# A change to a kernel

A Trainium2 kernel in raw Bass. Each change is traced through the code before it is run; then its result is given, and at the end why.

## The inputs

The reference program's inputs, by name, type and shape:

~~~text
x: float32 [2, 256, 64, 64]
L0_conv_gn_scale: float32 [256]
L0_conv_gn_bias: float32 [256]
L0_conv_w_qkv: float32 [768, 256]
L0_conv_b_qkv: float32 [768]
L0_conv_w_proj: float32 [256, 256]
L0_conv_b_proj: float32 [256]
L1_conv_bn1_g: float32 [256]
L1_conv_bn1_b: float32 [256]
L1_conv_qkv_dw: float32 [256, 1, 3, 3]
L1_conv_qkv_pw: float32 [768, 256]
L1_conv_rel_table: float32 [961, 8]
L1_conv_nq_g: float32 [8, 32]
L1_conv_nq_b: float32 [8, 32]
L1_conv_nk_g: float32 [8, 32]
L1_conv_nk_b: float32 [8, 32]
L1_conv_out_dw: float32 [256, 1, 3, 3]
L1_conv_out_pw: float32 [256, 256]
L1_conv_bn2_g: float32 [256]
L1_conv_bn2_b: float32 [256]
L1_conv_mlp_w: float32 [256, 256]
L2_conv_Wq: float32 [128, 256]
L2_conv_bq: float32 [128]
L2_conv_Wk: float32 [128, 256]
L2_conv_bk: float32 [128]
L2_conv_Wv: float32 [128, 256]
L2_conv_bv: float32 [128]
L2_conv_Wcat: float32 [1, 256]
L2_conv_Wexp: float32 [256, 128]
L2_conv_bexp: float32 [256]
L3_conv_gamma: float32 [256]
L3_conv_beta: float32 [256]
~~~

## The kernel

This version passes the check below. Parts that the changes do not touch are left out, as marked.

~~~python
from contextlib import ExitStack
import concourse.bass as bass
from concourse import mybir
F32 = mybir.dt.float32
BF16 = mybir.dt.bfloat16
U32 = mybir.dt.uint32
ALU = mybir.AluOpType
ACT = mybir.ActivationFunctionType
AX = mybir.AxisListType
ds = bass.ds
P = 128
B, C, IMG = 2, 256, 64
HW = IMG * IMG
KT = C // P
TB = 512
NTB = HW // TB
# ... lines 17 to 41 left out
SUM_SLOT, INV_SLOT = 2, 3
PROJ_SLOTS = (5, 7)
# ... lines 44 to 49 stand in the diff
HEADS1, RS = 8, 16
D1 = C // HEADS1
NKEY = RS * RS
JT = NKEY // P
REP = IMG // RS
TABLE = 2 * RS - 1
ROWS = TB // IMG
PAD = IMG + 2
TAPS = [(dy, dx) for dy in range(3) for dx in range(3)]
PE_TAPS = (4, 3)
VAR_ROWS = 64
# ... lines 61 to 77 left out
VEC, NVEC = {}, 0
# ... lines 79 to 81 left out
ARENA_WORDS = 36128
# ... lines 83 to 85 left out
def build(nc, x, w_qkv_t, w_proj_t, vectors, w1_t, w_out_t, mlp_t, k_norm, rel_table, w2_qk, w2_v_t, w2_exp_t, out):
    ctx = ExitStack()
    with ctx:
        def sb(name, shape, dt=F32):
            return ctx.enter_context(nc.sbuf_tensor(name, shape, dt))
        def sem(name):
            return ctx.enter_context(nc.semaphore(name))
        X = sb("X", [P, B, KT, HW])
        vec = sb("vec", [P, NVEC])
        ident = sb("ident", [P, P])
# ... lines 96 to 100 left out
        def col(name, k=0, n=1):
            return vec[:, VEC[name] + k:VEC[name] + k + n]
# ... lines 103 to 122 left out
        late = carver(0, ARENA_WORDS)
# ... lines 124 to 153 left out
        H = late([P, KT, PAD, PAD])
# ... lines 155 to 160 left out
        stats1 = late([P, KT, B, NTB, 6])
        mv1 = late([P, KT, 2])
        bn = late([P, 4, KT])
# ... lines 164 to 185 left out
        def carve(n, *names, **sizes):
            used[0] += n
            part = spare[:, used[0] - n:used[0]]
            return part.rearrange(f"p ({' '.join(names)}) -> p {' '.join(names)}", **sizes) if names else part
        table_words = table[:, :, :].rearrange("p h n -> p (h n)")
        w_mlp = table_words[:, 0:KT * C].rearrange("p (k c) -> p k c", k=KT)
        w2q = table_words[:, KT * C:(KT + 2) * C].rearrange("p (k c) -> p k c", k=2)
        w2v = table_words[:, (KT + 2) * C:(KT + 3) * C].rearrange("p (k c) -> p k c", k=KT)
        w2e = table_words[:, (KT + 3) * C:(KT + 4) * C]
        u_all = carve(KT * P, "k", "c", k=KT)
# ... lines 196 to 213 stand in the diff
        top_f = late([P, KT, 8])
        count = late([P, C])
        pick = carve(KT * C, "k", "c", k=KT)
        pick_t = carve(KT * C, "k", "c", k=KT)
        g3 = late([P, KT, 2, B])
        st3 = late([P, 6, KT, B])
# ... lines 220 to 222 left out
        misc = ctx.enter_context(nc.psum_tensor("misc", [P, TB], F32))
        bank = [st[0][:, 0, :], st[0][:, 1, :], st[1][:, 0, :], st[1][:, 1, :], mx[0][:, :], mx[1][:, :],
# ... lines 225 to 231 stand in the diff
        ch_mean_ready = sem("ch_mean_ready")
        group_mean_ready = sem("group_mean_ready")
# ... lines 234 to 272 left out
        early_stats = sem("early_stats")
# ... lines 274 to 284 left out
        h_ready = sem("h_ready")
        conv_part = sem("conv_part")
        conv_taken = sem("conv_taken")
        conv_step = sem("conv_step")
# ... lines 289 to 311 left out
        x_added = sem("x_added")
        mlp_in = sem("mlp_in")
        mlp_ready = sem("mlp_ready")
        mlp_added = sem("mlp_added")
        l2_a = sem("l2_a")
        l2_b = sem("l2_b")
        mix_a = sem("mix_a")
        mix_b = sem("mix_b")
        gate_ready = sem("gate_ready")
        s_relu_ready = sem("s_relu_ready")
        x3_ready = sem("x3_ready")
        sq3_ready = sem("sq3_ready")
        turned3 = sem("turned3")
        xt_ready = sem("xt_ready")
# ... lines 326 to 331 stand in the diff
        pick_ready = sem("pick_ready")
        pick_turned = sem("pick_turned")
# ... lines 334 to 338 left out
        out_ready = [sem(f"out_ready{k}") for k in range(KT)]
        stored = sem("stored")
# ... lines 341 to 349 left out
        def convs(n, i):
            return (i + n * NTB) * KT
        def dve_steps(n):
            return KT * (len(TAPS) - PE_TAPS[n % 2] - 1)
        def conv_steps(n, i):
            return i * dve_steps(n) + NTB * sum(dve_steps(c) for c in range(n))
        x_t = x.rearrange("b (k p) h w -> b p k (h w)", p=P)
        out_t = out.rearrange("b (k p) h w -> b p k (h w)", p=P)
# ... lines 358 to 368 stand in the diff
                        sp.dma_start(wproj2[half * DH:(half + 1) * DH, :, :],
                                     w_proj_t.rearrange("(h d) o -> d h o", d=DH)).then_inc(weights_loaded, 16)
            def load_weights():
                for dst, src in ((w1, w1_t), (w_out, w_out_t)):
                    sp.dma_start(dst[:, :, :], src.rearrange("(k p) o -> p k o", p=P)).then_inc(weights1_loaded, 16)
                sp.dma_start(k_gb[:, :, :], k_norm).then_inc(weights1_loaded, 16)
            def load_late_weights():
                sp.wait_ge(bias_part, B * KT)
                for dst, src in ((w_mlp, mlp_t), (w2v, w2_v_t)):
                    sp.dma_start(dst[:, :, :], src.rearrange("(k p) o -> p k o", p=P)).then_inc(weights2_loaded, 16)
                sp.dma_start(w2q[:, :, :], w2_qk).then_inc(weights2_loaded, 16)
                sp.dma_start(w2e[:, :], w2_exp_t).then_inc(weights2_loaded, 16)
            def load_table():
                for r in range(P // RS):
                    first = rel_table[:, r * TABLE:r * TABLE + BIAS_RUN]
                    src = bass.AP(first.tensor, first.offset, [[1, RS], [TABLE * TABLE, HEADS1], [1, BIAS_RUN]])
                    sp.dma_start(table[r * RS:(r + 1) * RS, :, 0:BIAS_RUN], src).then_inc(table_loaded, 16)
# ... lines 386 to 394 stand in the diff
            load_late_weights()
            store_out()
        @block.gpsimd
        def _(pool):
# ... lines 399 to 401 left out
            pool.memset(ident[:, :], 0.0).then_inc(pool_chain, 1)
# ... lines 403 to 416 left out
            def later_constants():
                pool.wait_ge(consts_ready, CONSTS)
                for n, name in enumerate(("dw1", "dw2")):
                    for k in range(KT):
                        for t in range(PE_TAPS[n]):
                            pool.tensor_scalar(diag[n][:, k, t, :], ident[:, :], col(name, k * 9 + t), 0.0,
                                               ALU.mult, ALU.add).then_inc(diag_ready, 1)
# ... lines 424 to 432 left out
                for half in range(KT):
# ... lines 434 to 436 left out
                    pool.wait_ge(pool1_chain, 3 + half)
                    pool.affine_select(out=rows, in_=rows, compare_op=ALU.is_ge, fill=0.0, base=D1 - 1,
                                       pattern=[[-1, NTB * P]], channel_multiplier=D1).then_inc(diag_ready, 1)
            pool.sem_inc(pool_sums, POOL_PAIRS)
            pool.sem_inc(pool_total_ready, 1)
            def sums(g):
                for j in range(1, POOL_PAIRS):
                    pool.wait_ge(exp_done, exps(g, j))
                    if j == 1:
                        pool.wait_ge(pool_total_ready, g + 1)
                        pool.tensor_tensor(acc_pool[:, :, :], prob[:, 0, :, :], prob[:, 1, :, :],
                                           ALU.add).then_inc(pool_sums, 2)
                    else:
                        pool.wait_ge(pool_sums, pool_summed(g, j - 1))
                        pool.tensor_tensor(acc_pool[:, :, :], acc_pool[:, :, :], prob[:, j % NBUF, :, :],
                                           ALU.add).then_inc(pool_sums, 1)
                pool.wait_ge(pool_sums, pool_summed(g, POOL_PAIRS - 1))
                pool.tensor_tensor(pool_total[:, :], acc_pool[:, 0, :], acc_pool[:, 1, :],
                                   ALU.add).then_inc(pool_total_ready, 1)
            for b in range(B):
# ... lines 457 to 460 left out
                with pool.Fori(0, NH) as h:
                    hh = h + b * NH
                    pool.wait_ge(y_added, hh * (NTB * KT) + KT)
                    pool.wait_ge(weights_loaded, 16 * 5)
# ... lines 465 to 469 left out
            pool.memset(H[:, :, :, :], 0.0).then_inc(border_ready, 1)
            later_constants()
        @block.scalar
        def _(act):
            def attention_layer():
                def prepare(hh, tail):
# ... lines 476 to 479 left out
                    for i in range(NTB):
                        cols = slice(i * TB, (i + 1) * TB)
                        act.wait_ge(qk_ready, hh * NTB + (i + 1))
                        for dst, half in ((q_hh[q, cols], q), (k_hl[k, cols], k)):
                            act.activation(dst, st[i // 2 % 2][half, i % 2, :], ACT.Identity,
                                           bias=b_head[half, 0:1]).then_inc(hi_done, 1)
# ... lines 486 to 499 left out
                def step(g, tb, tail, turn):
                    for j in range(NPAIR):
# ... lines 502 to 507 left out
                        act.activation(prob[:, j % NBUF, :, :], st[j % 2][:, :, :], ACT.Exp,
                                       scale=SCALE0).then_inc(exp_done, 1)
# ... lines 510 to 520 left out
                act.sem_inc(o_copied, 1)
                for b in range(B):
                    act.wait_ge(group_var_ready, b + 1)
                    act.activation(gn[:, 3, :], misc[:, 4:4 + KT], ACT.Sqrt, bias=eps[:, 0:1]).then_inc(sd_ready, 1)
                    prepare(b * NH, tail=False)
                    with act.Fori(0, NH - 1) as h:
# ... lines 527 to 529 left out
                    copy_out((b + 1) * NH * NTB - 1)
            def later_layers():
# ... lines 532 to 544 stand in the diff
                        n = (b * NTB + i) * KT
                        for m in range(KT):
                            act.wait_ge(q_ready, n + m + 1)
                            q_bank = bank[i % 2 * 2 + m][:, :]
                            act.activation(H[:, m, 1 + i * ROWS:1 + (i + 1) * ROWS, 1:1 + IMG],
                                           q_bank.rearrange("p (r c) -> p r c", c=IMG), ACT.Copy).then_inc(q_kept, 1)
                            if i > 0:
                                act.wait_ge(q_var_part, n - KT + m + 1)
                            act.activation(q_sq[:, m, :], q_bank, ACT.Square).then_inc(q_sq_ready, 1)
# ... lines 554 to 569 left out
                def layer1():
                    act.wait_ge(var1_ready, 1)
                    sqrt_of(bn[:, 0, :], mv1[:, :, 1], 0).then_inc(sd1_ready, 1)
# ... lines 573 to 576 left out
                        keys_and_queries(b)
                        outputs(b)
# ... lines 579 to 617 stand in the diff
            later_layers()
        @block.vector
        def _(dve):
            def attention_layer():
# ... lines 622 to 626 left out
                dve.sem_inc(mx_free, 2)
                dve.sem_inc(dve_sums, DVE_PAIRS)
                dve.sem_inc(y_added, KT)
# ... lines 630 to 632 left out
                dve.memset(k_h1[0:1, :], 1.0)
                link(dve.memset(k_h1[LO_ROW:LO_ROW + 1, :], 1.0))
# ... lines 635 to 644 stand in the diff
                        dve.wait_ge(early_stats, KT * NTB)
                    for k in range(KT):
# ... lines 647 to 655 left out
                    dve.tensor_tensor(gn[:, 4, :], gn[:, 4, :], gn[:, 1, :], ALU.add).then_inc(ch_spread_ready, 1)
# ... lines 657 to 664 left out
                    dve.tensor_tensor(b_v[:, :], misc[:, 16:16 + KT], col("b_v", 0, KT), ALU.add).then_inc(bv_ready, 1)
                    dve.wait_ge(out_bias_ready, b + 1)
                    dve.tensor_tensor(b_out[:, :], misc[:, 24:24 + KT], col("b_proj", 0, KT), ALU.add).then_inc(b_out_ready, 1)
                    dve.wait_ge(b_out_ready, b + 1)
                def prepare(hh, h, tail):
# ... lines 670 to 681 left out
                    for i in range(NTB + LAG):
# ... lines 683 to 685 left out
                        if i < NTB:
                            cols = slice(i * TB, (i + 1) * TB)
                            for dst, half, hi in ((q_lm[k, cols], q, q_hh[q, cols]), (k_hl[q, cols], k, k_hl[k, cols])):
                                dve.wait_ge(hi_done, (hh * NTB + i) * PARTS + 2)
                                dve.scalar_tensor_tensor(dst, st[i // 2 % 2][half, i % 2, :], b_head[half, 0:1], hi,
                                                         ALU.add, ALU.subtract).then_inc(lo_done, 1)
# ... lines 692 to 711 left out
                def pair_sum(g, i):
# ... lines 713 to 716 left out
                    else:
                        dve.wait_ge(dve_sums, dve_summed(g, i - 1))
                        dve.tensor_tensor(acc_dve[:, :, :], acc_dve[:, :, :], prob[:, j % NBUF, :, :],
                                          ALU.add).then_inc(dve_sums, 1)
                def all_sums(g):
                    pair_sum(g, DVE_PAIRS - 1)
                    dve.wait_ge(dve_sums, dve_summed(g, DVE_PAIRS - 1))
                    dve.tensor_tensor(total[:, :], acc_dve[:, 0, :], acc_dve[:, 1, :], ALU.add).then_inc(dve_folded, 1)
                    dve.wait_ge(dve_folded, g + 1)
                    dve.wait_ge(pool_total_ready, g + 2)
                    dve.tensor_tensor(total[:, :], total[:, :], pool_total[:, :], ALU.add).then_inc(total_ready, 1)
# ... lines 728 to 734 left out
                def add_out(g, tb, m, to):
                    dve.wait_ge(proj_ready, g * KT + (m + 1))
                    y = Y[:, m, ds(tb * TB, TB)]
                    dve.tensor_tensor(to[:, m, ds(tb * TB, TB)], misc[:, :], y, ALU.add).then_inc(y_added, 1)
# ... lines 739 to 768 left out
                def next_stats(b):
                    def f(j):
# ... lines 771 to 777 stand in the diff
                                    dve.wait_ge(layer0_done, 1)
                                    dve.bn_stats(first_stats[:, k, j - 1, :], X[:, 0, k, (j - 1) * TB:j * TB])\
                                        .then_inc(early_stats, 1)
                    return f
                for b in range(B):
                    if b == 0:
                        dve.wait_ge(weights_loaded, 16 * 5)
# ... lines 785 to 793 left out
                    dve.sem_inc(layer0_done, 1)
                    dve.wait_ge(layer0_done, b + 1)
            def later_layers():
                chain1 = [0]
                def link1(ins):
                    chain1[0] += 1
                    ins.then_inc(dve1_chain, 1)
                    dve.wait_ge(dve1_chain, chain1[0])
                def batch_stats(g, beta, n):
# ... lines 803 to 813 stand in the diff
                    last.then_inc(var1_ready, 1)
                    dve.wait_ge(var1_ready, n)
                    dve.wait_ge(sd1_ready, n)
                    link1(dve.reciprocal(bn[:, 1, :], bn[:, 0, :]))
                    link1(dve.tensor_tensor(bn[:, 2, :], bn[:, 1, :], col(g, 0, KT), ALU.mult))
                    link1(dve.tensor_tensor(bn[:, 1, :], mv1[:, :, 0], bn[:, 2, :], ALU.mult))
                    dve.tensor_tensor(bn[:, 3, :], col(beta, 0, KT), bn[:, 1, :], ALU.subtract).then_inc(affine1_ready, 1)
# ... lines 821 to 827 left out
                def convolve(n, name, after=None):
                    out_of = Z
                    def blk(i):
                        steps = conv_steps(n, i)
                        first = PE_TAPS[n % 2]
                        for t in range(first, 9):
                            dy, dx = TAPS[t]
                            for k in range(KT):
# ... lines 836 to 838 left out
                                if t == first:
                                    dve.wait_ge(conv_part, convs(n, i) + (k + 1))
# ... lines 841 to 843 left out
                                else:
                                    if t == first + 1:
                                        dve.wait_ge(conv_taken, convs(n, i) + (k + 1 + KT))
                                    else:
                                        dve.wait_ge(conv_step, steps + ((t - first - 2) * KT + k + 1))
                                    dve.scalar_tensor_tensor(dst, src, w, dst, ALU.mult, ALU.add).then_inc(conv_step, 1)
# ... lines 850 to 858 left out
                def downsample(b):
                    dve.wait_ge(conv_step, conv_steps(2 * b + 1, 0))
# ... lines 861 to 905 left out
                def keys(b):
# ... lines 907 to 934 left out
                    for m in range(KT):
                        dve.wait_ge(kk_ready, b * KT + m + 1)
                        link1(dve.tensor_tensor(kv[:, m, :], bank[6][:, m * P:(m + 1) * P], mean32[:, :], ALU.mult))
                        dve.tensor_scalar(kvg[:, m, :], kv[:, m, :], col("nq_g", m), None, ALU.mult).then_inc(kvm_ready, 1)
# ... lines 939 to 942 left out
                    for m in range(KT):
                        dve.wait_ge(bias_part, b * KT + m + 1)
                        dve.tensor_scalar(bias_v[:, m, :], bank[4 + m][:, 0:NKEY], 1.0 / D1, kv_c[:, m:m + 1],
                                          ALU.mult, ALU.add).then_inc(bias_v_ready, 1)
# ... lines 947 to 967 left out
                def add_attention(b):
                    def f(i):
                        n = (i + b * NTB) * KT
                        for m in range(KT):
                            dve.wait_ge(pw_ready, n + (m + 1))
                            xx = X[:, b, m, ds(i * TB, TB)]
                            dve.tensor_tensor(xx, bank[2 + m][:, :], xx, ALU.add).then_inc(x_added, 1)
# ... lines 975 to 990 stand in the diff
                        convolve(2 * b + 1, "dw2", add_attention(b))
                    dve.wait_ge(x_added, B * NTB * KT + KT)
                    batch_stats("bn2_g", "bn2_b", 2)
                def layer2_weights():
                    dve.wait_ge(l2_a, 1)
                    link1(dve.tensor_copy(u_col[:, :], bank[6][:, 0:KT]))
                    for k in range(KT):
                        dve.tensor_scalar(u_all[:, k, :], ones[:, :], u_col[:, k:k + 1], None, ALU.mult)
                    dve.tensor_scalar(b2all[:, 0, :], ones[:, :], col("bq"), None, ALU.mult)
                    dve.tensor_scalar(b2all[:, 1, :], ones[:, :], col("bk"), None, ALU.mult).then_inc(l2_b, 1)
                    dve.wait_ge(l2_a, 2)
                    link1(dve.tensor_copy(c2[:, 2:3], bank[6][:, 8:9]))
                    link1(dve.tensor_tensor(c2[:, 1:2], bank[6][:, 7:8], c2[:, 2:3], ALU.subtract))
# ... lines 1004 to 1035 stand in the diff
                        n = b * (HW // P) + c
                        dve.wait_ge(turned3, n + 1)
                        dve.tensor_copy(xt[:, n % 4, :], bank[2 + n % 2][:, 0:C]).then_inc(xt_ready, 1)
                def layer3():
                    dve.wait_ge(x3_ready, B * NTB * KT)
                    dve.wait_ge(sq3_ready, B * NTB * KT)
                    for q in range(2):
                        for b in range(B):
                            last = dve.tensor_reduce(tot3[:, :, q, b], sums3[:, q, b, :, :], AX.X, ALU.add)
                    last.then_inc(norm3_ready, 1)
                    dve.wait_ge(nrm3_ready, 1)
                    link1(dve.tensor_scalar(st3[:, 1, :, :], st3[:, 0, :, :], 1e-12, None, ALU.max))
                    link1(dve.reciprocal(st3[:, 0, :, :], st3[:, 1, :, :]))
# ... lines 1049 to 1054 stand in the diff
                        last.then_inc(gram_scaled, 1)
                        dve.wait_ge(gram_turned, b + 1)
                        for m in range(KT):
                            if b == 0:
                                last = dve.tensor_scalar(cos[:, m, :], bank[6 + m][:, 0:C], st3[:, 0, m, b:b + 1], None,
# ... lines 1060 to 1103 left out
                    dve.tensor_tensor(st3[:, 2, :, :], sq, st3[:, 5, :, :], ALU.subtract).then_inc(var3_ready, 1)
                    dve.wait_ge(sd3_ready, 1)
                    link1(dve.reciprocal(st3[:, 1, :, :], st3[:, 3, :, :]))
                    for k in range(KT):
                        last = dve.tensor_scalar(st3[:, 4, k, :], st3[:, 1, k, :], col("gamma", k), None, ALU.mult)
                    link1(last)
                    link1(dve.tensor_tensor(st3[:, 2, :, :], mean, st3[:, 4, :, :], ALU.mult))
                    for k in range(KT):
                        last = dve.tensor_scalar(st3[:, 5, k, :], st3[:, 2, k, :], -1.0, col("beta", k), ALU.mult, ALU.add)
# ... lines 1113 to 1127 stand in the diff
            later_layers()
        @block.tensor
        def _(pe):
            def attention_layer():
                pe.wait_ge(consts_ready, CONSTS)
                pe.wait_ge(weights_loaded, 16 * 5)
                pe.sem_inc(pv_done, NBUF)
# ... lines 1135 to 1210 left out
                def scores(g, tb, j):
                    cols = ds(tb * TB, TB)
# ... lines 1213 to 1288 left out
            def later_layers():
                def taps(n, name_i, i):
                    for k in range(KT):
# ... lines 1292 to 1297 left out
                        last.then_inc(conv_part, 1)
                def queries(b):
                    pe.wait_ge(conv_step, conv_steps(2 * b + 1, 0))
# ... lines 1301 to 1346 left out
                def outputs(b):
                    pe.wait_ge(q_rs_ready, b + 1)
                    for i in range(NTB):
                        n = (b * NTB + i) * KT
                        for m in range(KT):
                            half = slice(m * VAR_ROWS, (m + 1) * VAR_ROWS)
# ... lines 1353 to 1362 left out
                def pointwise(b, i):
                    n = (i + b * NTB) * KT
                    pe.wait_ge(conv_step, conv_steps(2 * b + 1, i) + dve_steps(1))
                    for m in range(KT):
                        pe.wait_ge(x_added, n + (m + 1))
                        for k in range(KT):
                            last = pe.matmul(bank[2 + m][:, :], w_out[:, k, m * P:(m + 1) * P], Z[:, k, ds(i * TB, TB)],
# ... lines 1370 to 1381 stand in the diff
                        pe.wait_ge(q_kept, (b + 1) * NTB * KT)
                        outputs(b)
                        pe.wait_ge(o_placed, (b + 1) * NTB * KT + KT)
                        taps(2 * b + 1, 1, 0)
                        with pe.Fori(1, NTB) as i:
# ... lines 1387 to 1389 left out
                def layer2_weights():
                    for k in range(KT):
                        pe.matmul(bank[6][:, k:k + 1], w2q[:, 0, k * P:(k + 1) * P], col("wq_c"), start=True, stop=False)
                        last = pe.matmul(bank[6][:, k:k + 1], w2q[:, 1, k * P:(k + 1) * P], col("wk_c"),
                                         start=False, stop=True)
                    last.then_inc(l2_a, 1)
                    pe.wait_ge(l2_b, 1)
                    pe.matmul(bank[6][:, 7:8], b2all[:, 0, :], col("wq_c"), start=True, stop=False)
                    pe.matmul(bank[6][:, 7:8], b2all[:, 1, :], col("wk_c"), start=False, stop=True)
                    for k in range(KT):
# ... lines 1400 to 1426 stand in the diff
                        last = pe.matmul(bank[n % 2][:, :], u_all[:, k, :], X[:, b, k, i * TB:(i + 1) * TB],
                                         start=(k == 0), stop=(k == KT - 1))
                    last.then_inc(gate_ready, 1)
                def turn(n):
                    b, c = n // (HW // P), n % (HW // P)
                    if n >= 2:
                        pe.wait_ge(xt_ready, n - 1)
                    for k in range(KT):
                        last = pe.transpose(bank[2 + n % 2][:, k * P:(k + 1) * P], X[:, b, k, c * P:(c + 1) * P], ident[:, :])
                    last.then_inc(turned3, 1)
                def gram(n):
# ... lines 1438 to 1444 stand in the diff
                def layer3():
                    pe.wait_ge(x3_ready, B * NTB * KT)
                    chunks = HW // P
                    turn(0)
                    for n in range(B * chunks):
                        if n + 1 < B * chunks:
                            turn(n + 1)
# ... lines 1452 to 1457 stand in the diff
                            for m in range(KT):
                                for k in range(KT):
                                    last = pe.transpose(bank[6 + m][:, k * P:(k + 1) * P], gram_s[:, k, m * P:(m + 1) * P],
                                                        ident[:, :])
# ... lines 1462 to 1471 left out
                                             tot3[:, d, :, :].rearrange("p q b -> p (q b)"), start=(d == 0), stop=(d == KT - 1))
                    last.then_inc(group_sums, 1)
# ... lines 1474 to 1484 stand in the diff
            later_layers()
def kernel(**inputs):
# ... lines 1487 to 1532 left out
~~~

## The check

Each version is built for the chip and then run in the instruction-level simulator with its race detector on. The run must end, and the outputs must be finite and agree with the reference within bounds. A version can fail by a data race, a semaphore race, a deadlock, NaN or inf, wrong values, a read of memory that it has not written, or a refusal by the build. The simulator fills memory that was never written with NaN and refuses most reads of bytes that still belong to an earlier tile.

## Change 1, to the kernel above

~~~diff
--- before.py
+++ after.py
@@ -44,6 +44,7 @@
 LO_ROW = 32
 PARTS = 4
 CONSTS = 6
+X_PIECES = 2
 LAG = 2
 TAIL_STAGES = 4
 assert max(PROJ_SLOTS) < TURN_SLOT
@@ -196,18 +197,18 @@
         u_col = late([P, KT])
         b2all = carve(2 * P, "k", "c", k=2)
         c2 = late([P, 4])
-        relu_h = carve(KT * TB, "k", "n", k=KT)
+        relu_h = carve(2 * KT * TB, "a", "k", "n", a=2, k=KT)
         xsum = late([P, B, KT, NTB])
         xs = late([P, B, KT])
         v_sum = late([P, B])
         mixed = late([P, B, KT])
-        s_relu = carve(TB)
+        s_relu = carve(2 * TB, "a", "n", a=2)
         sums3 = late([P, 2, B, KT, NTB])
         tot3 = late([P, KT, 2, B])
         junk = carve(TB)
         xt = carve(4 * C, "r", "c", r=4)
-        inv3 = late([P, B, KT])
         gram_s = carve(KT * C, "k", "c", k=KT)
+        gram_01 = carve(P)
         cos = carve(KT * C, "k", "c", k=KT)
         top = late([P, KT, 8])
         top_i = late([P, KT, 8], U32)
@@ -225,7 +226,7 @@
                 pvo[:, :], misc[:, :]]
         consts_ready = sem("consts_ready")
         ident_ready = sem("ident_ready")
-        x_loaded = [sem(f"x_loaded{b}") for b in range(B)]
+        x_loaded = [[[sem(f"x{b}_{k}_{piece}_loaded") for piece in range(X_PIECES)] for k in range(KT)] for b in range(B)]
         weights_loaded = sem("weights_loaded")
         pool_chain = sem("pool_chain")
         dve_chain = sem("dve_chain")
@@ -326,6 +327,8 @@
         gram_ready = sem("gram_ready")
         norm3_ready = sem("norm3_ready")
         nrm3_ready = sem("nrm3_ready")
+        gram_copied = sem("gram_copied")
+        gram_whole = sem("gram_whole")
         gram_scaled = sem("gram_scaled")
         gram_turned = sem("gram_turned")
         cos_added = sem("cos_added")
@@ -358,11 +361,13 @@
         block = ctx.enter_context(nc.Block())
         @block.sync
         def _(sp):
-            sp.dma_start(vec[:, :], vectors).then_inc(weights_loaded, 16)
             for b in range(B):
                 for k in range(KT):
-                    sp.dma_start(X[:, b, k, :], x_t[b, :, k, :]).then_inc(x_loaded[b], 16)
+                    for piece in range(X_PIECES):
+                        cols = slice(piece * HW // X_PIECES, (piece + 1) * HW // X_PIECES)
+                        sp.dma_start(X[:, b, k, cols], x_t[b, :, k, cols]).then_inc(x_loaded[b][k][piece], 16)
                 if b == 0:
+                    sp.dma_start(vec[:, :], vectors).then_inc(weights_loaded, 16)
                     sp.dma_start(wqkv[:, :, :], w_qkv_t.rearrange("(k p) o -> p k o", p=P)).then_inc(weights_loaded, 16)
                     sp.dma_start(wproj[:, :, :], w_proj_t.rearrange("(k p) o -> p k o", p=P)).then_inc(weights_loaded, 16)
                     for half in range(2):
@@ -386,9 +391,11 @@
             def store_out():
                 for b in range(B):
                     for k in range(KT):
-                        sp.wait_ge(out_ready[k], b + 1)
-                        sp.dma_start(out_t[b, :, k, :], X[:, b, k, :]).then_inc(stored, 16)
-                sp.wait_ge(stored, 16 * B * KT)
+                        for half in range(2):
+                            cols = slice(half * HW // 2, (half + 1) * HW // 2)
+                            sp.wait_ge(out_ready[k], 2 * b + half + 1)
+                            sp.dma_start(out_t[b, :, k, cols], X[:, b, k, cols]).then_inc(stored, 16)
+                sp.wait_ge(stored, 16 * B * KT * 2)
             sp.wait_ge(layer0_done, B)
             load_weights()
             load_table()
@@ -532,13 +539,15 @@
                 def sqrt_of(dst, src, e):
                     return act.activation(dst, src, ACT.Sqrt, bias=eps[:, e:e + 1])
                 def fill_h(b):
-                    if b > 0:
-                        act.wait_ge(conv_step, conv_steps(2 * b, 0))
-                        act.wait_ge(conv_part, convs(2 * b, 0))
-                    for k in range(KT):
-                        act.activation(H[:, k, 1:1 + IMG, 1:1 + IMG],
-                                       X[:, b, k, :].rearrange("p (r c) -> p r c", c=IMG), ACT.Identity,
-                                       scale=bn[:, 2, k:k + 1], bias=bn[:, 3, k:k + 1]).then_inc(h_ready, 1)
+                    for i in range(NTB):
+                        if b > 0:
+                            act.wait_ge(conv_step, conv_steps(2 * b - 1, min(i + 2, NTB)))
+                            act.wait_ge(conv_part, convs(2 * b - 1, min(i + 2, NTB)))
+                        for k in range(KT):
+                            act.activation(H[:, k, 1 + i * ROWS:1 + (i + 1) * ROWS, 1:1 + IMG],
+                                           X[:, b, k, i * TB:(i + 1) * TB].rearrange("p (r c) -> p r c", c=IMG), ACT.Identity,
+                                           scale=bn[:, 2, k:k + 1], bias=bn[:, 3, k:k + 1]).then_inc(h_ready, 1)
+                    act.sem_inc(h_ready, KT)
                 def keys_and_queries(b):
                     act.wait_ge(conv_step, conv_steps(2 * b + 1, 0))
                     for i in range(NTB):
@@ -579,39 +588,44 @@
                     act.wait_ge(var1_ready, 2)
                     sqrt_of(bn[:, 0, :], mv1[:, :, 1], 0).then_inc(sd1_ready, 1)
                 def mlp(b):
-                    with act.Fori(0, NTB) as i:
-                        n = (i + b * NTB) * KT
-                        act.wait_ge(mlp_ready, n + KT)
-                        for k in range(KT):
-                            act.activation(relu_h[:, k, :], X[:, b, k, ds(i * TB, TB)], ACT.Relu,
-                                           scale=bn[:, 2, k:k + 1], bias=bn[:, 3, k:k + 1]).then_inc(mlp_in, 1)
-                def gates(b):
                     for i in range(NTB):
                         n = b * NTB + i
-                        act.wait_ge(gate_ready, n + 1)
+                        if n >= 2:
+                            act.wait_ge(mlp_ready, (n - 1) * KT)
+                        for k in range(KT):
+                            act.activation(relu_h[:, n % 2, k, :], X[:, b, k, i * TB:(i + 1) * TB], ACT.Relu,
+                                           scale=bn[:, 2, k:k + 1], bias=bn[:, 3, k:k + 1]).then_inc(mlp_in, 1)
+                def gates():
+                    for n in range(B * NTB + 1):
+                        if n < B * NTB:
+                            act.wait_ge(gate_ready, n + 1)
+                            if n >= 2:
+                                act.wait_ge(x3_ready, (n - 1) * KT)
+                            act.activation(s_relu[:, n % 2, :], bank[n % 2][:, :], ACT.Relu, bias=c2[:, 1:2])\
+                                .then_inc(s_relu_ready, 1)
                         if n > 0:
-                            act.wait_ge(x3_ready, n * KT)
-                        act.activation(s_relu[:, :], bank[n % 2][:, :], ACT.Relu, bias=c2[:, 1:2]).then_inc(s_relu_ready, 1)
-                        for k in range(KT):
-                            act.wait_ge(x3_ready, n * KT + k + 1)
-                            if n * KT + k > 0:
-                                act.wait_ge(sq3_ready, n * KT + k)
-                            act.activation(junk[:, :], X[:, b, k, i * TB:(i + 1) * TB], ACT.Square,
-                                           accum_out=sums3[:, 1, b, k, i:i + 1]).then_inc(sq3_ready, 1)
+                            b, i = (n - 1) // NTB, (n - 1) % NTB
+                            for k in range(KT):
+                                act.wait_ge(x3_ready, (n - 1) * KT + k + 1)
+                                if n > 1 or k > 0:
+                                    act.wait_ge(sq3_ready, (n - 1) * KT + k)
+                                act.activation(junk[:, :], X[:, b, k, i * TB:(i + 1) * TB], ACT.Square,
+                                               accum_out=sums3[:, 1, b, k, i:i + 1]).then_inc(sq3_ready, 1)
                 def layer23():
                     act.wait_ge(affine1_ready, 2)
                     for b in range(B):
                         mlp(b)
-                    for b in range(B):
-                        gates(b)
+                    gates()
                     act.wait_ge(norm3_ready, 1)
                     act.activation(st3[:, 0, :, :], tot3[:, :, 1, :], ACT.Sqrt).then_inc(nrm3_ready, 1)
                     act.wait_ge(var3_ready, 1)
                     sqrt_of(st3[:, 3, :, :], st3[:, 2, :, :], 0).then_inc(sd3_ready, 1)
                     act.wait_ge(affine3_ready, 1)
                     for b in range(B):
-                        act.activation(X[:, b, 0, :], X[:, b, 0, :], ACT.Identity, scale=st3[:, 4, 0, b:b + 1],
-                                       bias=st3[:, 5, 0, b:b + 1]).then_inc(out_ready[0], 1)
+                        for half in range(2):
+                            xx = X[:, b, 0, half * HW // 2:(half + 1) * HW // 2]
+                            act.activation(xx, xx, ACT.Identity, scale=st3[:, 4, 0, b:b + 1],
+                                           bias=st3[:, 5, 0, b:b + 1]).then_inc(out_ready[0], 1)
                 layer1()
                 layer23()
             attention_layer()
@@ -635,10 +649,11 @@
                 dve.wait_ge(ident_ready, 1)
                 dve.tensor_copy(ident_bf[:, :], ident[:, :]).then_inc(consts_ready, 1)
                 def group_norm(b):
-                    dve.wait_ge(x_loaded[b], 16 * KT)
                     if b == 0:
                         for k in range(KT):
                             for i in range(NTB):
+                                if i % (NTB // X_PIECES) == 0:
+                                    dve.wait_ge(x_loaded[b][k][i // (NTB // X_PIECES)], 16)
                                 last = dve.bn_stats(stats[:, k, i, :], X[:, b, k, i * TB:(i + 1) * TB])
                             link(last)
                     else:
@@ -771,7 +786,7 @@
                         if 1 <= j <= NTB:
                             for k in range(KT):
                                 if b == 0:
-                                    dve.wait_ge(x_loaded[1], 16 * KT)
+                                    dve.wait_ge(x_loaded[1][k][(j - 1) // (NTB // X_PIECES)], 16)
                                     dve.bn_stats(stats[:, k, j - 1, :], X[:, 1, k, (j - 1) * TB:j * TB])\
                                         .then_inc(early_stats, 1)
                                 else:
@@ -803,11 +818,13 @@
                     for k in range(KT):
                         for b in range(B):
                             for i in range(NTB):
-                                if b > 0 or n > 1:
+                                if b > 0:
                                     last = dve.bn_stats(stats1[:, k, b, i, :], X[:, b, k, i * TB:(i + 1) * TB])
                         if n == 1:
                             dve.wait_ge(early_stats, 2 * KT * NTB)
                             last = dve.tensor_copy(stats1[:, k, 0, :, :], first_stats[:, k, :, :])
+                        else:
+                            dve.wait_ge(early_stats, 3 * KT * NTB)
                         link1(last)
                     for k in range(KT):
                         last = dve.bn_aggr(mv1[:, k, :], stats1[:, k, :, :, :].rearrange("p b i s -> p (b i s)"))
@@ -975,16 +992,20 @@
                     return f
                 def layer1():
                     dve.sem_inc(conv_taken, KT)
-                    dve.sem_inc(mlp_added, KT)
                     dve.sem_inc(x_added, KT)
                     dve.sem_inc(o_placed, KT)
                     batch_stats("bn1_g", "bn1_b", 1)
                     dve.wait_ge(weights1_loaded, 16 * 3)
                     centre_wq()
                     for b in range(B):
-                        dve.wait_ge(h_ready, (b + 1) * KT)
                         convolve(2 * b, "dw1")
                         downsample(b)
+                        if b > 0:
+                            dve.wait_ge(x_added, b * NTB * KT + KT)
+                            for k in range(KT):
+                                for i in range(NTB):
+                                    dve.bn_stats(stats1[:, k, b - 1, i, :], X[:, b - 1, k, i * TB:(i + 1) * TB])\
+                                        .then_inc(early_stats, 1)
                         keys(b)
                         outputs(b)
                         dve.wait_ge(o_placed, (b + 1) * NTB * KT + KT)
@@ -1004,32 +1025,34 @@
                     dve.tensor_scalar(c2[:, 0:1], col("bv"), float(HW), None, ALU.mult).then_inc(l2_b, 1)
                     dve.wait_ge(l2_b, 2)
                 def mlp(b):
-                    with dve.Fori(0, NTB) as i:
-                        n = (i + b * NTB) * KT
+                    for i in range(NTB):
+                        n = b * NTB + i
                         for m in range(KT):
-                            dve.wait_ge(mlp_ready, n + (m + 1 + KT))
-                            xx = X[:, b, m, ds(i * TB, TB)]
-                            dve.scalar_tensor_tensor(xx, bank[4 + m][:, :], col("bexp", m), xx, ALU.add, ALU.add)\
-                                .then_inc(mlp_added, 1)
-                def mixing(b):
-                    for k in range(KT):
-                        last = dve.tensor_reduce(xs[:, b, k:k + 1], X[:, b, k, :], AX.X, ALU.add)
+                            dve.wait_ge(mlp_ready, n * KT + m + 1)
+                            xx = X[:, b, m, i * TB:(i + 1) * TB]
+                            dve.scalar_tensor_tensor(xx, bank[4 + n % 2 * 2 + m][:, :], col("bexp", m), xx, ALU.add, ALU.add,
+                                                     accum_out=xsum[:, b, m, i:i + 1]).then_inc(mlp_added, 1)
+                def mixing():
+                    link1(dve.tensor_reduce(xs[:, :, :], xsum[:, :, :, :], AX.X, ALU.add))
+                    for k in range(KT):
+                        for b in range(B):
+                            last = dve.scalar_tensor_tensor(xs[:, b, k:k + 1], col("bexp", k), -float(HW),
+                                                            xs[:, b, k:k + 1], ALU.mult, ALU.add)
+                    last.then_inc(mix_a, 1)
+                    dve.wait_ge(mix_b, 1)
+                    dve.tensor_scalar(v_sum[:, :], bank[3][:, 0:B], c2[:, 0:1], None, ALU.add).then_inc(mix_a, 1)
+                    dve.wait_ge(mix_b, 2)
+                    for m in range(KT):
+                        last = dve.tensor_scalar(mixed[:, :, m], bank[3][:, 4 + m * B:4 + (m + 1) * B], 1.0 / HW, None,
+                                                 ALU.mult)
                     link1(last)
-                    for k in range(KT):
-                        last = dve.scalar_tensor_tensor(xs[:, b, k:k + 1], col("bexp", k), -float(HW), xs[:, b, k:k + 1],
-                                                        ALU.mult, ALU.add)
-                    last.then_inc(mix_a, 1)
-                    dve.wait_ge(mix_b, 2 * b + 1)
-                    dve.tensor_tensor(v_sum[:, b:b + 1], bank[7][:, 0:1], c2[:, 0:1], ALU.add).then_inc(mix_a, 1)
-                    dve.wait_ge(mix_b, 2 * b + 2)
-                    link1(dve.tensor_scalar(mixed[:, b, :], bank[7][:, 4:4 + KT], 1.0 / HW, None, ALU.mult))
                 def apply_gates(b):
                     for i in range(NTB):
                         n = b * NTB + i
                         dve.wait_ge(s_relu_ready, n + 1)
                         for k in range(KT):
                             xx = X[:, b, k, i * TB:(i + 1) * TB]
-                            dve.scalar_tensor_tensor(xx, s_relu[:, :], mixed[:, b, k:k + 1], xx, ALU.mult, ALU.add,
+                            dve.scalar_tensor_tensor(xx, s_relu[:, n % 2, :], mixed[:, b, k:k + 1], xx, ALU.mult, ALU.add,
                                                      accum_out=sums3[:, 0, b, k, i:i + 1]).then_inc(x3_ready, 1)
                 def evacuate_turned(b):
                     for c in range(HW // P):
@@ -1049,6 +1072,8 @@
                     for b in range(B):
                         evacuate_turned(b)
                         dve.wait_ge(gram_ready, b + 1)
+                        dve.tensor_copy(gram_01[:, :], bank[4][:, P:C]).then_inc(gram_copied, 1)
+                        dve.wait_ge(gram_whole, b + 1)
                         for m in range(KT):
                             last = dve.tensor_scalar(gram_s[:, m, :], bank[4 + m][:, 0:C], st3[:, 0, m, b:b + 1], None,
                                                      ALU.mult)
@@ -1113,15 +1138,17 @@
                     last.then_inc(affine3_ready, 1)
                     dve.wait_ge(affine3_ready, 1)
                     for b in range(B):
-                        dve.tensor_scalar(X[:, b, 1, :], X[:, b, 1, :], st3[:, 4, 1, b:b + 1], st3[:, 5, 1, b:b + 1],
-                                          ALU.mult, ALU.add).then_inc(out_ready[1], 1)
+                        for half in range(2):
+                            xx = X[:, b, 1, half * HW // 2:(half + 1) * HW // 2]
+                            dve.tensor_scalar(xx, xx, st3[:, 4, 1, b:b + 1], st3[:, 5, 1, b:b + 1],
+                                              ALU.mult, ALU.add).then_inc(out_ready[1], 1)
                 layer1()
                 layer2_weights()
                 for b in range(B):
                     mlp(b)
-                dve.wait_ge(mlp_added, B * NTB * KT + KT)
+                dve.wait_ge(mlp_added, B * NTB * KT)
+                mixing()
                 for b in range(B):
-                    mixing(b)
                     apply_gates(b)
                 layer3()
             attention_layer()
@@ -1370,12 +1397,11 @@
                                              start=(k == 0), stop=(k == KT - 1))
                         last.then_inc(pw_ready, 1)
                 def layer1():
-                    pe.sem_inc(mlp_ready, KT)
                     pe.wait_ge(diag_ready, CONSTS1)
                     pe.wait_ge(wq1_ready, KT)
                     for b in range(B):
-                        pe.wait_ge(h_ready, (b + 1) * KT)
                         with pe.Fori(0, NTB) as i:
+                            pe.wait_ge(h_ready, i * KT + (b * (NTB + 1) + 2) * KT)
                             taps(2 * b, 0, i)
                         queries(b)
                         keys(b)
@@ -1400,27 +1426,29 @@
                         last = pe.matmul(bank[6][:, 8:9], u_all[:, k, :], col("bexp", k), start=(k == 0), stop=(k == KT - 1))
                     last.then_inc(l2_a, 1)
                 def mlp(b):
-                    with pe.Fori(0, NTB) as i:
-                        n = (i + b * NTB) * KT
-                        pe.wait_ge(mlp_in, n + KT)
+                    for i in range(NTB):
+                        n = b * NTB + i
+                        pe.wait_ge(mlp_in, (n + 1) * KT)
+                        if n >= 2:
+                            pe.wait_ge(mlp_added, (n - 1) * KT)
                         for m in range(KT):
-                            pe.wait_ge(mlp_added, n + (m + 1))
                             for k in range(KT):
-                                last = pe.matmul(bank[4 + m][:, :], w_mlp[:, k, m * P:(m + 1) * P], relu_h[:, k, :],
-                                                 start=(k == 0), stop=(k == KT - 1))
+                                last = pe.matmul(bank[4 + n % 2 * 2 + m][:, :], w_mlp[:, k, m * P:(m + 1) * P],
+                                                 relu_h[:, n % 2, k, :], start=(k == 0), stop=(k == KT - 1))
                             last.then_inc(mlp_ready, 1)
-                def mixing(b):
-                    pe.wait_ge(mix_a, 2 * b + 1)
-                    for k in range(KT):
-                        last = pe.matmul(bank[7][:, 0:1], w2v[:, k, :], xs[:, b, k:k + 1], start=(k == 0), stop=(k == KT - 1))
+                def mixing():
+                    pe.wait_ge(mix_a, 1)
+                    for k in range(KT):
+                        last = pe.matmul(bank[3][:, 0:B], w2v[:, k, :], xs[:, :, k], start=(k == 0), stop=(k == KT - 1))
                     last.then_inc(mix_b, 1)
-                    pe.wait_ge(mix_a, 2 * b + 2)
-                    for m in range(KT):
-                        last = pe.matmul(bank[7][:, 4 + m:5 + m], w2e[:, m * P:(m + 1) * P], v_sum[:, b:b + 1],
+                    pe.wait_ge(mix_a, 2)
+                    for m in range(KT):
+                        last = pe.matmul(bank[3][:, 4 + m * B:4 + (m + 1) * B], w2e[:, m * P:(m + 1) * P], v_sum[:, :],
                                          start=True, stop=True)
                     last.then_inc(mix_b, 1)
                 def gates(b, i):
                     n = b * NTB + i
+                    pe.wait_ge(mlp_added, (n + 1) * KT)
                     if n >= 2:
                         pe.wait_ge(s_relu_ready, n - 1)
                     for k in range(KT):
@@ -1438,7 +1466,7 @@
                     b, c = n // (HW // P), n % (HW // P)
                     pe.wait_ge(xt_ready, n + 1)
                     for m in range(KT):
-                        last = pe.matmul(bank[4 + m][:, 0:C], xt[:, n % 4, m * P:(m + 1) * P], xt[:, n % 4, :],
+                        last = pe.matmul(bank[4 + m][:, m * P:C], xt[:, n % 4, m * P:(m + 1) * P], xt[:, n % 4, m * P:C],
                                          start=(c == 0), stop=(c == HW // P - 1))
                     if c == HW // P - 1:
                         last.then_inc(gram_ready, 1)
@@ -1452,6 +1480,8 @@
                         gram(n)
                         if n % chunks == chunks - 1:
                             b = n // chunks
+                            pe.wait_ge(gram_copied, b + 1)
+                            pe.transpose(bank[5][:, 0:P], gram_01[:, :], ident[:, :]).then_inc(gram_whole, 1)
                             pe.wait_ge(gram_scaled, b + 1)
                             if b > 0:
                                 pe.wait_ge(cos_added, b)
@@ -1474,11 +1504,13 @@
                 layer1()
                 pe.wait_ge(weights2_loaded, 16 * 4)
                 layer2_weights()
+                pe.wait_ge(l2_b, 2)
                 for b in range(B):
                     mlp(b)
                 for b in range(B):
-                    mixing(b)
                     for i in range(NTB):
+                        if b == 0 and i == 2:
+                            mixing()
                         gates(b, i)
                 layer3()
             attention_layer()
~~~

### Trace

**Step 1. The hunks in order.**
- `X_PIECES = 2` is a new constant.
- Carves: `relu_h` and `s_relu` double, `gram_01` (128 words) is new, `inv3` goes.
- `x_loaded` becomes eight semaphores. `gram_copied` and `gram_whole` are new.
- SP: X arrives in halves, `vec` is loaded after X batch 0, and the store goes in halves.
- ACT: `fill_h` works by tile on `H` and `h_ready`; `mlp`, `gates` and the final affine are reshaped.
- DVE: `group_norm`, `next_stats`, `batch_stats` and early statistics in `layer1` change, and its `h_ready` wait goes. `mlp` gains `xsum`, `mixing` covers both batches, `gram_01` is copied, the final affine is halved.
- PE: `h_ready` waits go inside the loop; `mlp` uses banks 4 to 7, `mixing` bank 3; `gates`, `gram` and the transpose change.

**Step 2. Space.** `relu_h` adds 1024 words, `s_relu` 512 and `gram_01` 128. The size of `spare` is left out, so no total can be formed. The printed lines show no further use of `inv3`.

**Step 3. Loads.** Each piece semaphore gets one DMA and only waits of 16, so no two DMAs share a count. In `group_norm`, i=0 waits for piece 0 and i=4 for piece 1 (4//4). In `next_stats`, j=4 gives 3//4=0, j=5 gives 1 and j=8 gives 1. `weights_loaded` still receives five DMAs, and every printed wait asks `16 * 5`. A smaller wait in an omitted line cannot be judged.

**Step 4. Does `fill_h(1)` overwrite H too early?** Tile i writes padded rows 8i+1 to 8i+8. Convolution tile t reads rows 8t to 8t+9, so tile i+1 is the last reader. With b=1, i=0, ACT waits `conv_steps(1, 2)` = 20+64 = 84 and `convs(1, 2)` = (2+8)·2 = 20, meaning tiles 0 and 1 are done. At i=3 it waits 50+64 = 114, five tiles. At i=6 and 7, `min` gives 8 and the value is 144, all tiles. The DVE first taps count on `conv_taken`, and a later tap of the same k waits for them. The write-after-read side is closed by these two waits.

**Step 5. Is H filled before it is read?** PE waits `i * KT + (b * (NTB + 1) + 2) * KT`. For b=0, i=0 that is 4, tiles 0 and 1; i=3 gives 10, five tiles; i=6 gives 16, all eight; i=7 gives 18, all eight plus the `sem_inc` of 2. For b=1 it starts at 22 = 18+4, again two tiles, and ends at 36. The DVE lost its own `h_ready` wait, but each tile's first tap waits `conv_part`, which PE increments after its wait. The totals agree.

**Step 6. Can `act.sem_inc(h_ready, KT)` come early?** It follows 16 activations on ACT with no wait between. The Trainium skill's PSUM page says a semaphore instruction is sequencer-only and is not a completion signal for engine work before it. If it ran at dispatch, the i=6 wait of 16 could be met by 14 activations plus 2, and row 57 would be read before tile 7 wrote it. In batch 0 the activations have no waits between them, so even the first wait of 4 could be met early. At 18 and 36 every activation is needed regardless. Whether this builder's `sem_inc` runs ahead of its engine's queue does not follow from the printed code. `dve.sem_inc(layer0_done, 1)` is also used after engine work, but the lines before it are left out. The suspicion stays open as a possible race.

**Step 7. Early statistics.** `x_added` at b=1 must reach 16+2 = 18, the preset plus batch 0's sixteen additions. `early_stats` counts 16, 16 and 16, so 48 equals `3 * KT * NTB`. For n=2 only b=1 is recomputed, and X batch 0 does not change before `mlp`. The values match.

**Step 8. MLP ring.** ACT n=2 rewrites `relu_h[:, 0]` after `mlp_ready` 2, which is n=0 finished; n=15 waits 28, which is n=13. PE n=2 rewrites banks 4 and 5 after `mlp_added` 2. DVE n=0 waits 1 and 2, and n=15 waits 31 and 32. Both presets went together with their offsets. Banks 6 and 7 are first written at n=1. Bank 6's earlier DVE reads precede the second `l2_b` increment, and the new `pe.wait_ge(l2_b, 2)` covers them. The scalar_tensor_tensor has one PSUM tensor input, which is legal.

**Step 9. Mixing.** `xsum` is fully written, since all 32 slots precede `mlp_added` 32, on which DVE waits. The reduction yields `[P, B, KT]`, and subtracting `bexp * HW` repeats the old formula. PE writes bank 3 columns 0:2, then 4:6 and 6:8. The second group's start clears bits, not data, and DVE has already read columns 0:2 because PE waits `mix_a` 2. `xs[:, :, k]` is a `[P, 2]` moving operand matching `bank[3][:, 0:B]`. `mixed[:, :, m]` takes `[P, 2]`, and `link1(last)` precedes its use.

**Step 10. Do the gates deadlock?** PE issues gates 0 and 1, then `mixing()`, which needs only DVE after all MLP tiles; PE's own MLP work precedes it. ACT serves n=0 and n=1, then blocks on `x3_ready` 1 until DVE finishes mixing. PE's n=2 needs `s_relu_ready` 1, already given. ACT n=2 waits `x3_ready` 2 before reusing `s_relu[:, 0]`. At n=16 ACT only squares tile 15, giving `sq3_ready` 32. `junk` is ordered by the running `sq3_ready` wait. No cycle exists.

**Step 11. Gram.** Bank 4 holds rows 0:128 over 256 columns, bank 5 only columns 128:256. DVE copies `bank[4][:, P:C]` after `gram_ready`, PE transposes it into `bank[5][:, 0:P]` after `gram_copied`, and DVE scales after `gram_whole`. Symmetry makes the block right. The transpose clears bank 5's bits while no group is open there, and the data stays. For n=31, `turn(32)` needs `xt_ready` 31 and `gram(31)` needs 32, both given before DVE waits. PE's next gram waits `gram_scaled`.

**Step 12. Stores.** ACT and DVE each give four increments, and SP waits 1, 2, 3, 4 per k. `stored` ends at 16·8 = 128, the count asked. Each half is disjoint.

**Step 13. Weighing.** Counts, banks and values close everywhere. One exposure remains: the `sem_inc` in step 6, a possible early fill of `h_ready`, which would appear as a semaphore race or a data race on H. It depends on how that increment is ordered behind ACT's queue. If it follows the activations, the riskiest new access is PE's read of H in `taps(2 * b, 0, i)`, closed by `pe.wait_ge(h_ready, i * KT + (b * (NTB + 1) + 2) * KT)`. The forecast is a pass, with real doubt left by that line.

Verdict before the run: it passes the check (chance of passing: 62 in 100).

### Result

The version failed with a semaphore race.

~~~text
SemaphoreRace: PE (I-11029) waits for semaphore $166 h_ready >= 4, which can be met by Activation (I-2314) (incremented it to 1), Activation (I-2315) (incremented it to 2), Activation (I-2316) (incremented it to 3), Activation (I-2317) (incremented it to 4) and also by Activation (I-2314) (incremented it to 1), Activation (I-2315) (incremented it to 2), Activation (I-2330) (incremented it to 18): on hardware the wait may pass after either.
~~~

## Trying a fix

Step 6 found this. The message's wait `h_ready >= 4` is its first PE wait; I-2330, credited with 18, matches `act.sem_inc(h_ready, KT)`, able to replace I-2316 and I-2317. The repair must put that increment after all sixteen counted activations of its batch.

~~~diff
--- before.py
+++ after.py
@@ -548,4 +548,5 @@
                                            X[:, b, k, i * TB:(i + 1) * TB].rearrange("p (r c) -> p r c", c=IMG), ACT.Identity,
                                            scale=bn[:, 2, k:k + 1], bias=bn[:, 3, k:k + 1]).then_inc(h_ready, 1)
+                    act.wait_ge(h_ready, (b * (NTB + 1) + NTB) * KT)
                     act.sem_inc(h_ready, KT)
                 def keys_and_queries(b):
~~~

ACT now waits for 16 in batch 0 and 34 in batch 1, sums that only the activations complete, so the extra two come after every increment that PE's smaller waits count. PE's totals 18 and 36 stay. The new wait needs nothing after itself, so it adds no deadlock, and no space is used. The remaining risk is another fault hidden behind this one, in the reshaped MLP, mixing or gram code. Chance of passing: 85 in 100.

The patched version passed the check.

The run confirms that the patched version ends with correct outputs and no race reported; it was not run on a chip. The patch cures the fault: no smaller wait can be met with the padding. It gives up only ACT issuing past this point before the activations complete. PE could instead take its last tile outside the `Fori` with its own wait, so that no padding is needed; that form was not run.

## Why change 1 failed

The Trainium skill's PSUM page gives the rule: a sequencer-only semaphore instruction waits for earlier engine work to be dispatched, not completed. Before the change `h_ready` had no padding: each activation raised it on completion, and PE and DVE waited for `(b + 1) * KT`, which needed them all.

A chip could be harmed: the i=6 wait for 16 could pass on 14 activations plus 2, and stale row 57 would be read. The exact pair reported is less likely there, because ScalarE's queue is 8 deep and sixteen activations precede the increment. Neither is run.

The trace in hindsight. Step 6 found the right line, the right rule, and even the reported wait met early. Its error was the close: it said that whether `sem_inc` runs ahead of the engine's queue "does not follow from the printed code", although the PSUM page it had just cited says such an increment is no completion signal. It also weighed `dve.sem_inc(layer0_done, 1)` as a possible precedent, which shows nothing about this place.

Step 5 read each PE wait below 18 and 36 as a number of finished tiles. Its arithmetic is right, but before the patch those counts did not prove the tiles filled, since the padding could stand in for two activations. Step 13 then turned an open race into a forecast of a pass. The printed code was enough: sixteen activations, no wait on their completion before the `sem_inc`, and PE waits below the batch total on the same semaphore.

The patched version keeps every total, so the sums of step 5 still hold, 18 and 36 among them, and its smaller counts now prove the tiles it names. So do those of step 4: 84, 20, 114 and 144.

To carry over. When a change pads a progress semaphore with a standalone `sem_inc` after engine instructions that increment it too, test every smaller wait for being met with the padding early. An increment attached to the last engine instruction reports its completion; a standalone one after it, with no wait or drain between, does not.
